# A change to a kernel

A Trainium2 kernel in raw Bass. Each change is traced through the code before it is run; then its result is given, and at the end why.

## The inputs

From the reference program:

~~~python
kernel_name = 'mk_gnn_resnorm_d1_gnn_r8_07de26'
~~~

The reference program's inputs, by name, type and shape:

~~~text
x: float32 [12500, 64]
src: int32 [400000]
dst: int32 [400000]
L0_gnn_w_lin: float32 [64, 64]
L0_gnn_b_lin: float32 [64]
L0_gnn_enc_in_w: float32 [64, 192]
L0_gnn_enc_in_b: float32 [192]
L0_gnn_enc_out_w: float32 [64, 64]
L0_gnn_enc_out_b: float32 [64]
L0_gnn_enc_ff_w: float32 [64, 64]
L0_gnn_enc_ff_b: float32 [64]
L0_gnn_pma_lin_w: float32 [64, 64]
L0_gnn_pma_lin_b: float32 [64]
L0_gnn_pma_seed: float32 [1, 64]
L0_gnn_pma_in_w: float32 [64, 192]
L0_gnn_pma_in_b: float32 [192]
L0_gnn_pma_out_w: float32 [64, 64]
L0_gnn_pma_out_b: float32 [64]
L0_gnn_pma_ff_w: float32 [64, 64]
L0_gnn_pma_ff_b: float32 [64]
L0_gnn_dec_in_w: float32 [64, 192]
L0_gnn_dec_in_b: float32 [192]
L0_gnn_dec_out_w: float32 [64, 64]
L0_gnn_dec_out_b: float32 [64]
L0_gnn_dec_ff_w: float32 [64, 64]
L0_gnn_dec_ff_b: float32 [64]
~~~

## The kernel

This version passes the check below. Parts that the changes do not touch are left out, as marked.

~~~python
from contextlib import ExitStack
import concourse.bass as bass
from concourse import mybir
ALU = mybir.AluOpType
ACT = mybir.ActivationFunctionType
F32 = mybir.dt.float32
I32 = mybir.dt.int32
BF16 = mybir.dt.bfloat16
AX_X = mybir.AxisListType.X
P = 128
D = 64
DEG = 32
QUADS = P // DEG
OCT = 8
PAIRS = OCT // 2
OCTS_PER_IT = P // (QUADS * OCT)
RING = 8
# ... lines 18 to 20 left out
SAMPLES = 1250
SAMPLE_TILES = 10
ROW = 3 * D
# ... lines 24 to 29 stand in the diff
L_NORM = 3
L_ATTEND = 4
# ... lines 32 to 44 left out
AT_SEARCH = -6
AT_STRETCH = -8
AT_SHIFT = -4
AT_ROWS = -15
class Step:
    def __init__(self, group, at, octets):
        self.group, self.at, self.looped, self.octets = group, at, not isinstance(group, int), octets
# ... lines 52 to 54 left out
    def batch(self, lag):
        return self.group * (PERIOD // 2) + (self.at - lag) // 2
    def iteration(self, lag):
# ... lines 58 to 63 stand in the diff
        return self.looped or 0 <= self.at - lag < self.octets
    def has_batch(self, lag):
        return (self.at - lag) % 2 == 0 and (self.looped or 0 <= self.at - lag < self.octets)
    def has_iteration(self, lag):
        return (self.at - lag) % 4 == 0 and (self.looped or 0 <= self.at - lag < self.octets)
def wait(eng, sem, count):
    if isinstance(count, int) and count <= 0:
        return
    eng.wait_ge(sem, count)
def wait_apart(eng, sem, count, passed):
    if isinstance(count, int) and count <= 0:
        return
    eng.wait_ge(sem, count)
    if not isinstance(count, int):
        eng.sem_inc(passed, 1)
def gnn_kernel(nc, a, out):
    x, src, dst = a["x"], a["src"], a["dst"]
    w = {k[len("L0_gnn_"):]: v for k, v in a.items() if k.startswith("L0_gnn_")}
    N, E = x.shape[0], src.shape[0]
    ITS = -(-N // P)
    NPAD = ITS * P
# ... lines 85 to 90 stand in the diff
    assert x.shape[1] == D and SAMPLES * STRIDE == E and STRIDE % DEG == 0 and WIN < 512 and ITS % 2 == 0
    SAMPLE_ROWS = SAMPLES // SAMPLE_TILES
    assert (SAMPLES - 1) // 16 * 16 == SAMPLES - 2 and ITS - (CHUNKS - 1) * CHUNK == 2 and CHUNKS > STAGED
# ... lines 94 to 99 stand in the diff
        return min(max(-(-N // QUADS) - octet * OCT, 0), OCT)
    LOOP_FROM = L_Y + 1
    GROUPS = (OCTETS - LOOP_FROM) // PERIOD - 1
    LOOP_TO = LOOP_FROM + PERIOD * GROUPS
    END = OCTETS + L_Y
    EARLY = (LOOP_TO - 1 - L_Y) // OCTS_PER_IT + 1
    NORM_PARTS = 7
    PARTS = [(EARLY * i // NORM_PARTS, EARLY * (i + 1) // NORM_PARTS) for i in range(NORM_PARTS)] + [(EARLY, ITS)]
    assert LOOP_TO + 1 + 2 * NORM_PARTS < END
    with ExitStack() as ctx:
        def sb(name, shape, dt=F32):
            return ctx.enter_context(nc.sbuf_tensor(name, shape, dt))
        def sem(name):
            return ctx.enter_context(nc.semaphore(name))
        win_table = nc.dram_tensor("win_table", (SAMPLES, 2 * WIN), I32).ap()
        table = nc.dram_tensor("node_table", (N, ROW), F32).ap()
        gathered = sb("gathered", [P, RING, OCT * ROW])
        probs_diag = sb("probs_diag", [P, 2, 2 * OCT, P])
        qT = sb("qT", [P, 4, 512])
        hT = sb("hT", [P, RING, 512])
        h_apart = sb("h_apart", [P, 2, PAIRS, QUADS, 2, DEG])
        h2 = sb("h2", [P, 2, 512])
        xb = sb("xb", [P, 2, 512])
# ... lines 123 to 129 stand in the diff
        share = sb("share", [P, 16])
        idx = sb("idx", [P, 4, DEG], I32)
        count_turned = sb("count_turned", [P, DEG])
        count_slot = sb("count_slot", [P, ITS * DEG])
        rows = sb("rows", [P, ITS, D])
# ... lines 135 to 141 left out
        pool_part = sb("pool_part", [P, 512])
# ... lines 143 to 152 left out
        ident = sb("ident", [P, P])
# ... lines 154 to 157 left out
        iota_j = sb("iota_j", [P, DEG])
# ... lines 159 to 162 left out
        wtab = sb("wtab", [P, ROW])
# ... lines 164 to 181 left out
        samples = sb("samples", [P, SAMPLES])
        sample_i = sb("sample_i", [SAMPLE_ROWS, SAMPLE_TILES], I32)
# ... lines 184 to 196 stand in the diff
        below_bits = sb("below_bits", [P, BITS], I32)
        bit_of = sb("bit_of", [P, BITS], I32)
        count = sb("count", [P, 2, 1])
# ... lines 200 to 205 stand in the diff
        ps_slots = ps_scores.rearrange("p o (t j) -> p o t j", j=DEG)
        ps_iota = ps[:, B_S, 256:256 + DEG]
# ... lines 208 to 211 left out
        ps_samples = psf[:, 5 * 512:5 * 512 + SAMPLES]
# ... lines 213 to 215 left out
        w_tab = sem("w_tab")
        w_tab_pe = sem("w_tab_pe")
        samples_in = sem("samples_in")
        samples_ps = sem("samples_ps")
        samples_sb = sem("samples_sb")
        table_in = sem("table_in")
        out_done = sem("out_done")
        pool_cst = sem("pool_cst")
        pool_zero = sem("pool_zero")
        dve_zero = sem("dve_zero")
        parts_zero = sem("parts_zero")
        dve_chain = sem("dve_chain")
        prep = sem("prep")
# ... lines 229 to 233 left out
        x_turned = sem("x_turned")
        x_copied = sem("x_copied")
# ... lines 236 to 245 stand in the diff
        shifted = sem("shifted")
        count_ok = sem("count_ok")
        counts_read = sem("counts_read")
        g_in = [sem(f"g_in{i}") for i in range(RING)]
        idx_ready = sem("idx_ready")
# ... lines 251 to 299 left out
        ln_inv = sem("ln_inv")
        ln_shifted = sem("ln_shifted")
# ... lines 302 to 307 stand in the diff
            with eng.Fori(0, GROUPS) as group:
                for k in range(PERIOD):
                    body(Step(group, LOOP_FROM + k, OCTETS))
# ... lines 311 to 313 left out
        def vec(name, lo=0, hi=D):
# ... lines 315 to 347 left out
        POOL_CONSTS = 4
        X_PARTS = [(0, 12), (12, 32), (32, 52), (52, 76), (76, FULL)]
        def part_of(m):
            return sum(1 for lo, _ in X_PARTS if lo <= m) - 1 if m < FULL else len(X_PARTS)
        def by_partition(t):
            return t[0:FULL * P].rearrange("(p m) d -> p m d", m=FULL)
        @block.sync
        def _(sp):
            sp.dma_start(sample_i[:, :], dst.rearrange("(p k n) -> p k n", k=SAMPLE_TILES, n=STRIDE)[:, :, 0],
                         allow_slow_non_contiguous=True).then_inc(samples_in, 16)
            sp.wait_ge(dve_zero, 1)
            sp.dma_start(rows[0:LAST, FULL, :], x[N - LAST:N, :]).then_inc(x_in[len(X_PARTS)], 16)
            for i, (lo, hi) in enumerate(X_PARTS):
# ... lines 361 to 380 stand in the diff
                             bass.AP(tensor=edges.tensor, offset=0, ap=[[STRIDE, whole], [1, WIN]])
                             ).then_inc(table_in, 16)
                sp.dma_start(win_table[whole:SAMPLES, c * WIN:(c + 1) * WIN],
# ... lines 384 to 386 left out
            for part, (lo, end) in enumerate(PARTS):
                sp.wait_ge(normed, part + 1)
                hi = min(end, ITS - 1)
                sp.dma_start(by_partition(out)[:, lo:hi, :], rows[:, lo:hi, :]).then_inc(out_done, 16)
                stores += 1
                if end == ITS:
                    sp.dma_start(out[N - LAST:N, :], rows[0:LAST, ITS - 1, :]).then_inc(out_done, 16)
# ... lines 394 to 396 left out
        def _(pool):
            nc.gpsimd.iota(node_i[:, 0:FULL], [[1, FULL]], 0, QUADS * FULL).then_inc(pool_cst, 1)
            nc.gpsimd.iota(node_i[:, FULL:ITS], [[1, 1]], FULL * P, QUADS).then_inc(pool_cst, 1)
            nc.gpsimd.iota(iota_ji[:, :], [[1, DEG]], 0, 0).then_inc(pool_cst, 1)
            nc.gpsimd.memset(ident[:, :], 0.0).then_inc(pool_zero, 1)
            pool.wait_ge(pool_zero, 1)
            def one_where_zero(view, pattern, base, mult=1):
                nc.gpsimd.affine_select(out=view, in_=view, compare_op=ALU.not_equal, fill=1.0, base=base,
                                        pattern=pattern, channel_multiplier=mult).then_inc(pool_cst, 1)
            one_where_zero(ident[:, :], [[-1, P]], 0)
            def gather_windows(u, buffer, at):
                wait_apart(pool, win_idx_ready, u - (DIRECT - 1), pool_passed)
                pool.indirect_dma_start(
                    out=windows[:, buffer, 0:2 * WIN], out_offset=None, in_=win_table,
                    in_offset=bass.IndirectOffsetOnAxis(ap=win_idx[:, at:at + 1], axis=0)).then_inc(win_in[buffer], 16)
            def gather_direct(u):
# ... lines 413 to 433 stand in the diff
                        pool.wait_ge(table_in, 64)
                    at = s.slot(AT_STRETCH, PERIOD) // OCTS_PER_IT
                    gather_windows(s.iteration(AT_STRETCH), at % 2, at)
# ... lines 437 to 442 stand in the diff
                        out=gathered[:, s.slot(0, RING), t * ROW:(t + 1) * ROW], out_offset=None, in_=table,
                        in_offset=bass.IndirectOffsetOnAxis(
                            ap=idx[:, first // DEG, first % DEG + t:first % DEG + t + 1], axis=0),
                    ).then_inc(g_in[s.slot(0, RING)], 16)
# ... lines 447 to 500 stand in the diff
            pe.transpose(ps[0:D, 3, 3 * D:4 * D], d_in[:, 2 * D:3 * D], ident[0:D, 0:D]).then_inc(prep_pe, 1)
            pe.matmul(ps[0:D, 4, 0:1], p_in[:, 0:D], c_("seed"), start=True, stop=True).then_inc(prep_pe, 1)
            pe.matmul(ps[0:D, 4, 1:2], wraw[:, 0:D], c_("b_lin"), start=True, stop=True).then_inc(prep_pe, 1)
            pe.matmul(ps[0:D, 4, 2:3], wraw[:, 2 * D:3 * D], c_("b_lin"), start=True, stop=True).then_inc(prep_pe, 1)
            pe.wait_ge(prep, 1)
            pe.matmul(ps[:, 6, D:D + 1], both(wkT2_), c_("bq1"), start=True, stop=True).then_inc(prep_pe, 1)
            pe.matmul(ps[:, 6, 3 * D:3 * D + 1], both(wo2), c_("bv1"), start=True, stop=True).then_inc(prep_pe, 1)
            pe.matmul(ps[:, 6, 3 * D + 1:3 * D + 2], both(wkT2), c_("qs"), start=True, stop=True).then_inc(prep_pe, 1)
            pe.matmul(ps[:, 6, 3 * D + 2:3 * D + 3], both(wide), c_("bk2"), start=True, stop=True).then_inc(prep_pe, 1)
# ... lines 510 to 512 left out
                      ).then_inc(prep_pe, 1)
            pe.matmul(ps[0:D, 7, 0:D], wv23[:, 0, :], mats["p_out"][:, :], start=True, stop=True).then_inc(prep_pe, 1)
# ... lines 515 to 520 stand in the diff
                    mm = pe.transpose(ps[:, bank, p * P:(p + 1) * P],
                                      gathered[:, s.slot(0, RING), lo:lo + 2 * ROW - 2:3], ident[:, :])
                return mm
            def step(s):
                if s.has(L_ATTEND):
# ... lines 526 to 528 left out
                    for p in range(PAIRS):
                        for h in range(2):
                            lo = (2 * p + h) * ROW + 2
                            mm = pe.matmul(ps[D * h:D * h + D, B_AV, p * P:(p + 1) * P],
# ... lines 533 to 546 left out
                if s.has(L_BACK):
# ... lines 548 to 552 left out
                    for p in range(PAIRS):
                        mm = pe.transpose(ps[:, B_HX, p * P:(p + 1) * P],
                                          xp[:, s.slot(L_BACK, 2), p * P:(p + 1) * P], ident[:, :])
                    mm.then_inc(back_ps, 1)
                    c = s.slot(L_BACK, OCTS_PER_IT)
                    if c == 0:
                        wait(pe, s2_sb, s.iteration(L_BACK))
                    for p in range(PAIRS):
                        mm = pe.matmul(ps_seed[DEG * c:DEG * c + DEG, :], seed_u[:, 6 - 2 * p:38 - 2 * p],
                                       xp[:, s.slot(L_BACK, 2), p * P:(p + 1) * P],
                                       start=(p == 0), stop=(p == PAIRS - 1))
                    mm.then_inc(seed_ps, 1)
# ... lines 565 to 572 stand in the diff
                    wait(pe, h2_sb, s.octet(L_FF - 1))
                    pe.matmul(ps[:, B_FF, :], ff_diag[:, :], h2[:, s.slot(L_FF, 2), :], start=True, stop=True
# ... lines 575 to 581 left out
                if s.has_iteration(L_POOL):
                    wait(pe, weights2_ok, s.iteration(L_POOL) + 1)
                    wait(pe, y_ok, s.iteration(L_POOL))
                    wait(pe, back_sb, s.octet(L_POOL - OCTS_PER_IT))
                    for c in range(OCTS_PER_IT):
                        mm = pe.matmul(ps[DEG * c:DEG * c + DEG, B_POOL, :],
# ... lines 588 to 594 left out
                if s.has_iteration(L_OUT):
                    if s.has_iteration(L_WEIGHTS):
                        wait(pe, weights2_ok, s.iteration(L_WEIGHTS) + 1)
# ... lines 598 to 602 left out
                if s.has_batch(L_SCORES):
                    wait(pe, p_norm, s.batch(L_SCORES))
                    wait(pe, q_sb, s.octet(L_SCORES - 2))
                    wait_apart(pe, h_parted, s.octet(L_SCORES - 2) * 2, pe_passed)
                    if s.has_iteration(L_SCORES):
                        m = s.iteration(L_SCORES)
                        wait_apart(pe, count_ok, m + 1, pe_passed)
                        par = s.slot(L_SCORES, RING) // OCTS_PER_IT
                        pe.matmul(ps_counts[:, 0:QUADS], fold, count_quad[:, par, :], start=True, stop=True)
                        pe.matmul(ps_counts[:, QUADS:QUADS + 1], pool_perm, count[:, par, :], start=True, stop=True)
                    for o in range(2):
                        for p in range(PAIRS):
                            for q in range(QUADS):
                                lo = p * P + DEG * q
                                mm = pe.matmul(
# ... lines 618 to 621 left out
                    mm.then_inc(s_ps, 1)
            def fin_op(s, lag, ready, out_, lhs, rhs):
                wait_apart(pe, ready, s.iteration(lag) + 1, pe_passed)
                if rhs is ident:
                    mm = pe.transpose(out_, lhs[:, :], rhs[0:lhs.shape[0], 0:lhs.shape[0]])
                else:
                    mm = pe.matmul(out_, lhs[:, :], rhs[:, :], start=True, stop=True)
                mm.then_inc(fin_ps, 1)
            steps(pe, step)
        @block.scalar
        def _(act):
            def copy(o, i):
# ... lines 634 to 654 stand in the diff
                    nc.scalar.activation(hid1[:, :], ps_fin[0:D, :], ACT.Identity, bias=c_("b1")).then_inc(hid1_ok, 1)
                if s.has_iteration(L_OUT):
                    wait(act, fin_ps, s.iteration(L_OUT) * 6 + 4)
                    nc.scalar.activation(hid2[:, :], ps_fin[0:D, :], ACT.Identity, bias=c_("b3")).then_inc(hid2_ok, 1)
                if s.has_iteration(L_SEED_T):
                    wait(act, s2_diff, s.iteration(L_SEED_T) + 1)
                    nc.scalar.activation(scores2[:, :], scores2[:, :], ACT.Exp).then_inc(p2_exp, 1)
                if s.has_iteration(L_DEC1):
                    wait(act, fin_ps, s.iteration(L_DEC1) * 6 + 1)
                    copy(pooledT[:, :], ps_fin[0:D, :]).then_inc(pooledT_ok, 1)
# ... lines 665 to 668 left out
                if s.has(0):
# ... lines 670 to 679 left out
                    wait(act, h2_sb, s.octet(RING - 1))
                    copy(hT[:, s.slot(0, RING), :], ps[:, B_HX, :]).then_inc(h_sb, 1)
# ... lines 682 to 686 left out
                if s.has_batch(L_SOFTMAX):
                    wait(act, s_diff, s.batch(L_SOFTMAX) + 1)
# ... lines 689 to 695 stand in the diff
                                     ).then_inc(ln_std, 1)
            steps(act, step)
            deviation(EARLY, ITS, 2)
        @block.vector
        def _(dve):
            V = nc.vector
            chained = [0]
            def link(ins):
                chained[0] += 1
                ins.then_inc(dve_chain, 1)
                dve.wait_ge(dve_chain, chained[0])
# ... lines 707 to 720 stand in the diff
                                       float(-(QUADS * DEG - 1) * FULL * q), None, ALU.add)
            link(last)
            for q in range(QUADS):
                last = V.tensor_scalar(node_f[DEG * q:DEG * q + DEG, FULL:ITS], node_i[DEG * q:DEG * q + DEG, FULL:ITS],
# ... lines 725 to 733 left out
            def weights_done(ins, n):
                ins.then_inc(w_tab, 1)
                dve.wait_ge(w_tab, n)
            dve.wait_ge(w_first, 16 * len(FIRST_LOADS))
            V.tensor_copy(wtab[:, 1:ROW:3], wlin[:, :])
            dve.wait_ge(w_tab_pe, 2)
            V.tensor_copy(wlinT, ps[0:D, 3, 0:D])
            V.tensor_copy(wkT2_[:, 1, :], ps[0:D, 3, D:2 * D])
            weights_done(V.tensor_copy(wkT2_[:, 0, :], ps[0:D, 3, D:2 * D]), 1)
            dve.wait_ge(w_tab_pe, 4)
            for i in range(2):
# ... lines 745 to 765 stand in the diff
                dve.wait_ge(sampled, count)
            def rows_of(u, at):
                count_rows(u, at, u + 1)
                V.tensor_scalar(win_idx[:, at:at + 1], win_row[:, at:at + 1], -1.0, None, ALU.add).then_inc(win_idx_ready, 1)
            def elements_of(u):
                count_rows(u, u % 2, u + 1)
                V.tensor_scalar(win_first[:, u:u + 1], win_row[:, u % 2:u % 2 + 1], -1.0, float(STRIDE), ALU.add, ALU.mult
                                ).then_inc(win_first_ok, 1)
# ... lines 774 to 787 stand in the diff
                V.tensor_scalar(flags[1][:, :], dst_win, node, None, ALU.is_lt, ALU.add, accum_out=below[:, :]
                                ).then_inc(found, 1)
                V.tensor_scalar(flags[2][:, :], dst_win, node, None, ALU.is_le, ALU.add, accum_out=upto[:, :]
                                ).then_inc(found, 1)
                dve.wait_ge(found, u * 2 + 2)
                V.tensor_copy(below_i[:, :], below[:, :]).then_inc(found_int, 1)
                V.tensor_scalar(count[:, h, :], upto[:, :], below[:, :], float(DEG), ALU.subtract, ALU.min
                                ).then_inc(found_int, 1)
                dve.wait_ge(found_int, u * 2 + 2)
                V.tensor_tensor(below_bits[:, :], below_i[:, :].broadcast_to((P, BITS)), bit_of[:, :], ALU.bitwise_and
                                ).then_inc(bits_ok, 1)
                V.tensor_scalar(count_quad[:, h, :], quad_of[:, :], count[:, h, :], None, ALU.mult).then_inc(count_ok, 1)
                V.transpose(count_turned[:, :], count[:, h, :].broadcast_to((P, DEG))).then_inc(bits_ok, 1)
                wait_apart(dve, bits_ok, u * 2 + 2, dve_passed)
                V.tensor_copy(count_slot[:, bass.ds(u * DEG, DEG)], count_turned[:, :])
            def shift(u, buffer, bits):
                src_win = windows[:, buffer, WIN:2 * WIN + DEG]
                for b in bits:
                    far = min((1 << b) - 1, WIN - (1 << b)) + DEG
                    V.copy_predicated(src_win[:, 0:far], below_bits[:, b:b + 1].broadcast_to((P, far)),
                                      src_win[:, 1 << b:(1 << b) + far]).then_inc(shifted, 1)
                    wait_apart(dve, shifted, u * BITS + (BITS - b), dve_passed)
            def index_of(buffer, at):
# ... lines 811 to 844 stand in the diff
                V.tensor_copy(t, mats["enc_out"][:, :])
            for i in range(2):
# ... lines 847 to 862 left out
            link(V.tensor_tensor(c_("b1"), c_("b1"), c_("seed"), ALU.add))
            for t, n in ((ff_diag, P), (mats["p_ff"], D), (mats["d_ff"], D)):
# ... lines 865 to 873 stand in the diff
                if s.has_batch(L_SOFTMAX):
                    n = s.batch(L_SOFTMAX)
                    dve.wait_ge(s_ps, n + 1)
                    V.tensor_tensor(
                        empty[:, :].rearrange("p (o t j) -> p o t j", o=2, j=DEG),
                        ps_iota.unsqueeze(1).unsqueeze(1).broadcast_to((P, 2, OCT, DEG)),
                        count_slot[:, bass.ds(n * 16, 16)].rearrange("p (o t) -> p o t", o=2).unsqueeze(3).broadcast_to(
                            (P, 2, OCT, DEG)), ALU.is_ge).then_inc(mask_ok, 1)
# ... lines 882 to 938 left out
                part = -1 if s.looped else s.at - (LOOP_TO + 1)
                if part == 0:
                    moments(0, EARLY, 0)
                part = part // 2 - 1 if part % 2 == 0 and part // 2 <= NORM_PARTS else -1
# ... lines 943 to 990 left out
                if s.has_iteration(L_POOL):
                    m = s.iteration(L_POOL)
                    dve.wait_ge(pool_ps, m + 1)
                    V.tensor_tensor(pool_part[:, :].rearrange("p (t d) -> p t d", d=D),
                                    ps[:, B_POOL, :].rearrange("p (t d) -> p t d", d=D),
                                    tile_of[:, :].unsqueeze(2).broadcast_to((P, OCT, D)), ALU.mult
                                    ).then_inc(pool_own, 1)
                    dve.wait_ge(pool_own, m + 1)
                    wait(dve, fin_ps, m * 6 - 5 if s.looped or m > 0 else 0)
                    V.tensor_reduce(pooled[:, :], pool_part[:, :].rearrange("p (t d) -> p d t", d=D), AX_X, ALU.add
                                    ).then_inc(pooled_ok, 1)
# ... lines 1002 to 1017 stand in the diff
                for q in range(first, last):
                    lo = DEG * q
                    V.transpose(probs_diag[lo:lo + DEG, s.slot(L_NORM, 4) // 2, :, lo:lo + DEG],
                                pr[lo:lo + DEG, :].rearrange("p (t j) -> p t j", j=DEG)).then_inc(p_diag, 1)
            def out_rows(s):
                m = s.iteration(L_OUT)
                if s.has_iteration(L_WEIGHTS):
                    dve.wait_ge(seedT_ps, s.iteration(L_WEIGHTS) + 1)
# ... lines 1026 to 1044 left out
            def moments(lo, hi, before):
                dve.wait_ge(stats_ok, hi)
                mean, half, var = (lnv[:, i, lo:hi] for i in range(3))
# ... lines 1048 to 1057 left out
            def by_row(part, i):
                lo, hi = PARTS[part]
                return lnv[:, i, lo:hi].unsqueeze(2).broadcast_to((P, hi - lo, D))
            def norm_shift(part):
                lo, hi = PARTS[part]
                if lo in (0, EARLY):
                    first, last = (0, EARLY) if lo == 0 else (EARLY, ITS)
# ... lines 1065 to 1068 left out
            def norm_scale(part):
                lo, hi = PARTS[part]
# ... lines 1071 to 1092 left out
~~~

## The check

Each version is built for the chip and then run in the instruction-level simulator with its race detector on. The run must end, and the outputs must be finite and agree with the reference within bounds. A version can fail by a data race, a semaphore race, a deadlock, NaN or inf, wrong values, a read of memory that it has not written, or a refusal by the build. The simulator fills memory that was never written with NaN and refuses most reads of bytes that still belong to an earlier tile. The race detector takes semaphore waits and drains, with what follows from them, as order. Queue order serves between TensorE's matmuls and transposes, except in the row-tile case below; on another engine it does not order a compute instruction's write after an earlier compute instruction's read, whatever the distance. It also counts as data races, when nothing orders them, two engines on one PSUM bank and 32-partition quadrant, reads included; two matmuls from different row tiles of one tiling mode into one bank and quadrant; and two Pool instructions in which different Q7 cores both read or both write the same 16 partitions, the cores being counted from each operand's start partition. A wait on an engine's compute instruction covers its earlier compute instructions. Most reads of SBUF or PSUM bytes last written under another tensor's name are refused, padding included.

## Change 1, to the kernel above

~~~diff
--- before.py
+++ after.py
@@ -24,6 +24,8 @@
 CHUNK = 4
 STAGED = 16
 DIRECT = 4
+FILLED = 3
+DIRECT_BUFFER = (0, 1, 2, 0)
 PERIOD = 16
 L_SCORES = 1
 L_SOFTMAX = 2
@@ -58,6 +60,8 @@
         return self.group * (PERIOD // 4) + (self.at - lag) // 4
     def round(self, lag):
         return self.group * (PERIOD // RING) + (self.at - lag) // RING
+    def period(self, lag):
+        return self.group + (self.at - lag) // PERIOD
     def slot(self, lag, n):
         return (self.at - lag) % n
     def has(self, lag):
@@ -85,6 +89,7 @@
     LAST = N - (ITS - 1) * P
     FULL = ITS - 1
     CHUNKS = -(-ITS // CHUNK)
+    FILLS = 2 * FILLED
     OCTETS = -(-N // (QUADS * OCT))
     STRIDE = E // SAMPLES
     WIN = STRIDE + DEG
@@ -94,6 +99,20 @@
     assert STAGED * CHUNK * ROW == RING * OCT * ROW
     BITS = 9
     SHIFTS = 6
+    FILL_AFTER = (13, 16, 19, 22)
+    ITEMS = [item for c in range(CHUNKS)
+             for item in [("chunk", c)] + [("fill", f) for f, at in enumerate(FILL_AFTER) if at == c]]
+    AHEAD = len(ITEMS)
+    ITEMS += [("fill", f) for f in range(len(FILL_AFTER), FILLS)]
+    def pairs_in(i):
+        kind, n = ITEMS[i]
+        return (min((n + 1) * CHUNK, ITS) - n * CHUNK) // 2 if kind == "chunk" else CHUNK // 2
+    def place_of(i):
+        kind, n = ITEMS[i]
+        return n if kind == "fill" or n < STAGED else STAGED // 2 + (n - STAGED) % (STAGED // 2)
+    def kept_from(i):
+        kind, n = ITEMS[i]
+        return n if kind == "fill" else n - STAGED // 2 if n >= STAGED else None
     def tiles_of(octet):
         if not isinstance(octet, int):
             return OCT
@@ -123,7 +142,7 @@
         xp = sb("xp", [P, 2, 512])
         xp_rows = sb("xp_rows", [P, RING, 512])
         empty = sb("empty", [P, 512])
-        consts = sb("consts", [P, 512])
+        consts = sb("consts", [P, 2 * P])
         probs = sb("probs", [P, 2, 512])
         top = sb("top", [P, 16])
         total = sb("total", [P, 16])
@@ -184,13 +203,13 @@
         sample_f = sb("sample_f", [SAMPLE_ROWS, SAMPLE_TILES])
         sample_diag = xp_rows[0:SAMPLE_ROWS, :, :].rearrange("p s n -> p (s n)")[
             :, 24 * D:24 * D + SAMPLES].rearrange("p (k r) -> p k r", k=SAMPLE_TILES)
-        ones = sb("ones", [SAMPLE_ROWS, P])
-        flags = [sb(f"flags{i}", [P, n]) for i, n in enumerate((SAMPLES, WIN, WIN))]
+        ones = pool_part[0:SAMPLE_ROWS, 0:P]
+        flags = [sb(f"flags{i}", [P, n], BF16) for i, n in enumerate((SAMPLES, WIN, WIN))]
         win_row = sb("win_row", [P, 4])
         win_idx = sb("win_idx", [P, 4], I32)
         win_first = sb("win_first", [P, DIRECT])
         win_elem = sb("win_elem", [P, DIRECT], I32)
-        windows = sb("windows", [P, 2, 2 * WIN + DEG], I32)
+        windows = sb("windows", [P, 3, 2 * WIN + DEG], I32)
         below = sb("below", [P, 1])
         below_i = sb("below_i", [P, 1], I32)
         upto = sb("upto", [P, 1])
@@ -200,6 +219,7 @@
         count_quad = sb("count_quad", [P, 2, QUADS])
         staged = gathered[:, :, :].rearrange("p s n -> p (s n)").rearrange("p (c n) -> p c n", c=STAGED)
         turned = qT[:, 0:2, 0:2 * P]
+        x_slots = hT[:, RING // 2:RING, :].rearrange("p s n -> p (s n)")
         ps = ctx.enter_context(nc.psum_tensor("ps", [P, 8, 512], F32))
         B_Q, B_HX, B_S, B_AV, B_FF, B_POOL, B_SEED = 0, 1, 2, 4, 5, 6, 7
         ps_scores = ps[:, B_S:B_S + 2, :].rearrange("p o n -> p (o n)").rearrange("p (o n) -> p o n", o=2)[:, :, 0:256]
@@ -236,10 +256,11 @@
         tab_ps = sem("tab_ps")
         tab_even = sem("tab_even")
         tab_odd = sem("tab_odd")
-        tab_out = [sem(f"tab_out{i}") for i in range(-(-CHUNKS // 8))]
+        tab_out = [sem(f"tab_out{i}") for i in range(-(-CHUNKS // 4))]
+        x_got = [sem(f"x_got{i}") for i in range(FILLS)]
         samples_read = sem("samples_read")
         x_in = [sem(f"x_in{i}") for i in range(6)]
-        win_in = [sem(f"win_in{i}") for i in range(2)]
+        win_in = [sem(f"win_in{i}") for i in range(3)]
         found = sem("found")
         found_int = sem("found_int")
         bits_ok = sem("bits_ok")
@@ -302,6 +323,9 @@
         normed = sem("normed")
         pe_passed, pool_passed, dve_passed = sem("pe_passed"), sem("pool_passed"), sem("dve_passed")
         block = ctx.enter_context(nc.Block())
+        def gathers_of(s, lag, tiles):
+            first = 1 if s.slot(lag, RING) < FILLED else 0
+            return s.round(lag) * (16 * OCT) + (16 * tiles - 16 * OCT * first)
         def steps(eng, body):
             for t in range(LOOP_FROM):
                 body(Step(0, t, OCTETS))
@@ -361,20 +385,20 @@
                 sp.dma_start(rows[:, lo:hi, :], by_partition(x)[:, lo:hi, :]).then_inc(x_in[i], 16)
             sp.wait_ge(dve_zero, 2)
             later = WEIGHT_LOADS + DIAG_LOADS
-            for c in range(CHUNKS):
-                for d_, s_ in later[c::CHUNKS]:
+            for i, (kind, c) in enumerate(ITEMS):
+                if kind == "fill":
+                    continue
+                for d_, s_ in later[c:12 * len(later):12] if c < 12 else []:
                     sp.dma_start(d_, s_).then_inc(w_in, 16)
-                sp.wait_ge(tab_even, c + 1)
-                sp.wait_ge(tab_odd, c + 1)
+                sp.wait_ge(tab_even, i + 1)
+                sp.wait_ge(tab_odd, i + 1)
+                chunk = staged[:, place_of(i), :]
                 if c < CHUNKS - 1:
                     sp.dma_start(by_partition(table)[:, c * CHUNK:(c + 1) * CHUNK, :],
-                                 staged[:, c % STAGED, :].rearrange("p (m n) -> p m n", m=CHUNK)
-                                 ).then_inc(tab_out[c // 8], 16)
+                                 chunk.rearrange("p (m n) -> p m n", m=CHUNK)).then_inc(tab_out[c // 4], 16)
                 else:
-                    sp.dma_start(by_partition(table)[:, FULL - 1, :], staged[:, c % STAGED, 0:ROW]
-                                 ).then_inc(tab_out[c // 8], 16)
-                    sp.dma_start(table[N - LAST:N, :], staged[0:LAST, c % STAGED, ROW:2 * ROW]
-                                 ).then_inc(tab_out[c // 8], 16)
+                    sp.dma_start(by_partition(table)[:, FULL - 1, :], chunk[:, 0:ROW]).then_inc(tab_out[c // 4], 16)
+                    sp.dma_start(table[N - LAST:N, :], chunk[0:LAST, ROW:2 * ROW]).then_inc(tab_out[c // 4], 16)
             whole = (SAMPLES - 1) // 16 * 16
             for c, edges in enumerate((dst, src)):
                 sp.dma_start(win_table[0:whole, c * WIN:(c + 1) * WIN],
@@ -413,21 +437,27 @@
                 pool.wait_ge(win_elem_ready, u + 1)
                 for c, edges in enumerate((dst, src)):
                     pool.indirect_dma_start(
-                        out=windows[:, u % 2, c * WIN:(c + 1) * WIN], out_offset=None,
+                        out=windows[:, DIRECT_BUFFER[u], c * WIN:(c + 1) * WIN], out_offset=None,
                         in_=edges.rearrange("(n o) -> n o", o=1),
-                        in_offset=bass.IndirectOffsetOnAxis(ap=win_elem[:, u:u + 1], axis=0)).then_inc(win_in[u % 2], 16)
-            for u in range(2):
+                        in_offset=bass.IndirectOffsetOnAxis(ap=win_elem[:, u:u + 1], axis=0)).then_inc(win_in[DIRECT_BUFFER[u]], 16)
+            nc.gpsimd.memset(probs_diag[:, :, :, :], 0.0).then_inc(parts_zero, 1)
+            nc.gpsimd.memset(h_apart[:, :, :, :, :, :], 0.0).then_inc(parts_zero, 1)
+            for u in range(3):
                 gather_direct(u)
+            pool.wait_ge(idx_ready, 1)
+            for t in range(FILLED * OCT):
+                pool.indirect_dma_start(
+                    out=x_slots[:, t * D:(t + 1) * D], out_offset=None, in_=x,
+                    in_offset=bass.IndirectOffsetOnAxis(ap=idx[:, 0, t:t + 1], axis=0)).then_inc(x_got[t // CHUNK], 16)
             for i in range(len(tab_out)):
-                stored = 2 if i == len(tab_out) - 1 else 8
+                stored = 2 if i == len(tab_out) - 1 else 4
                 pool.wait_ge(tab_out[i], 16 * stored)
             def step(s):
                 if not s.has(0):
                     return
-                if not s.looped and s.at in (0, 12 + AT_STRETCH):
-                    u = 2 + (s.at > 0)
-                    pool.wait_ge(idx_ready, u - 1)
-                    gather_direct(u)
+                if not s.looped and s.at == 12 + AT_STRETCH:
+                    pool.wait_ge(idx_ready, 2)
+                    gather_direct(3)
                 if s.has_iteration(AT_STRETCH) and (s.looped or s.at >= 16 + AT_STRETCH):
                     wait_apart(pool, idx_ready, s.iteration(AT_STRETCH) - 1, pool_passed)
                     if not s.looped and s.at == 16 + AT_STRETCH:
@@ -437,6 +467,8 @@
                 wait_apart(pool, av_ps, s.octet(RING - 1), pool_passed)
                 if s.has_iteration(0):
                     wait_apart(pool, idx_ready, s.iteration(0) + 1, pool_passed)
+                if not s.looped and s.at < FILLED:
+                    return
                 first = s.slot(0, PERIOD) * OCT
                 for t in range(tiles_of(s.octet(0))):
                     pool.indirect_dma_start(
@@ -447,54 +479,64 @@
             steps(pool, step)
         @block.tensor
         def _(pe):
+            flat = sample_diag[:, :, :].rearrange("p k r -> p (k r)")
+            def spread(lo, hi):
+                pe.matmul(ps_samples[:, lo:hi], ones, flat[:, lo:hi], start=True, stop=True).then_inc(samples_ps, 1)
+            def both(t):
+                return t.rearrange("p a b -> p (a b)")
+            pe.wait_ge(samples_sb, 1)
+            spread(0, 512)
             pe.wait_ge(w_first, 16 * len(FIRST_LOADS))
             pe.wait_ge(pool_cst, POOL_CONSTS)
             pe.transpose(ps[0:D, 3, 0:D], wlin[0:D, :], ident[0:D, 0:D]).then_inc(w_tab_pe, 1)
             pe.transpose(ps[0:D, 3, D:2 * D], wraw[:, D:2 * D], ident[0:D, 0:D]).then_inc(w_tab_pe, 1)
+            spread(512, 1024)
             pe.wait_ge(w_tab, 1)
             pe.matmul(ps[0:D, 4, 0:D], wraw[:, 0:D], wlinT, start=True, stop=True).then_inc(w_tab_pe, 1)
             pe.matmul(ps[0:D, 4, D:2 * D], wraw[:, 2 * D:3 * D], wlinT, start=True, stop=True).then_inc(w_tab_pe, 1)
+            spread(1024, SAMPLES)
             pe.wait_ge(w_tab, 2)
-            def both(t):
-                return t.rearrange("p a b -> p (a b)")
             pe.matmul(ps[:, 3, 2 * D:3 * D], both(wqT2), wkT2_[:, 0, :], start=True, stop=True).then_inc(w_tab_pe, 1)
             pe.matmul(ps[:, 3, 3 * D:4 * D], both(wvT2), mats["enc_out"][:, :], start=True, stop=True
                       ).then_inc(w_tab_pe, 1)
-            pe.wait_ge(samples_sb, 1)
-            flat = sample_diag[:, :, :].rearrange("p k r -> p (k r)")
-            for lo in range(0, SAMPLES, 512):
-                hi = min(lo + 512, SAMPLES)
-                pe.matmul(ps_samples[:, lo:hi], ones[:, :], flat[:, lo:hi], start=True, stop=True
-                          ).then_inc(samples_ps, 1)
-            def turn_x(c):
-                last = min((c + 1) * CHUNK, ITS)
-                for i in sorted({part_of(m) for m in range(c * CHUNK, last)}):
-                    pe.wait_ge(x_in[i], 16)
-                wait(pe, x_copied, c - 1)
-                for k in range((last - c * CHUNK) // 2):
-                    m = c * CHUNK + 2 * k
-                    mm = pe.transpose(ps[:, c % 2, k * P:(k + 1) * P],
-                                      rows[:, m:m + 2, :].rearrange("p m d -> p (m d)"), ident[:, :])
+            def turn_x(i):
+                kind, n = ITEMS[i]
+                wait(pe, x_copied, i - 1)
+                if kind == "fill":
+                    pe.wait_ge(x_got[n], 16 * CHUNK)
+                    for k in range(CHUNK // 2):
+                        lo = (CHUNK * n + 2 * k) * D
+                        mm = pe.transpose(ps[:, i % 2, k * P:(k + 1) * P], x_slots[:, lo:lo + 2 * D], ident[:, :])
+                else:
+                    last = min((n + 1) * CHUNK, ITS)
+                    for part in sorted({part_of(m) for m in range(n * CHUNK, last)}):
+                        pe.wait_ge(x_in[part], 16)
+                    for k in range((last - n * CHUNK) // 2):
+                        m = n * CHUNK + 2 * k
+                        mm = pe.transpose(ps[:, i % 2, k * P:(k + 1) * P],
+                                          rows[:, m:m + 2, :].rearrange("p m d -> p (m d)"), ident[:, :])
                 mm.then_inc(x_turned, 1)
-            turn_x(0)
-            for c in range(CHUNKS):
-                if c + 1 < CHUNKS:
-                    turn_x(c + 1)
-                if c == 0:
-                    pe.wait_ge(w_tab, 3)
-                pe.wait_ge(x_copied, c + 1)
-                wait(pe, tab_even, c - 1)
-                wait(pe, tab_odd, c - 1)
-                if c == 1:
-                    pe.wait_ge(samples_read, 1)
-                for k in range((min((c + 1) * CHUNK, ITS) - c * CHUNK) // 2):
-                    for h in range(2):
-                        mm = pe.matmul(ps[:, 4 + c % 2 - 2 * h, k * ROW:(k + 1) * ROW],
-                                       turned[D * h:D * h + D, c % 2, k * P:(k + 1) * P],
-                                       wtab[D * h:D * h + D, :], start=True, stop=True)
-                mm.then_inc(tab_ps, 1)
-            pe.wait_ge(tab_even, CHUNKS)
-            pe.wait_ge(tab_odd, CHUNKS)
+            def rows_made(lo, hi):
+                turn_x(lo)
+                for i in range(lo, hi):
+                    if i + 1 < hi:
+                        turn_x(i + 1)
+                    if i == 0:
+                        pe.wait_ge(w_tab, 3)
+                    pe.wait_ge(x_copied, i + 1)
+                    wait(pe, tab_even, i - 1)
+                    wait(pe, tab_odd, i - 1)
+                    if i == 1:
+                        pe.wait_ge(samples_read, 1)
+                    for k in range(pairs_in(i)):
+                        for h in range(2):
+                            mm = pe.matmul(ps[:, 4 + i % 2 - 2 * h, k * ROW:(k + 1) * ROW],
+                                           turned[D * h:D * h + D, i % 2, k * P:(k + 1) * P],
+                                           wtab[D * h:D * h + D, :], start=True, stop=True)
+                    mm.then_inc(tab_ps, 1)
+            rows_made(0, AHEAD)
+            pe.wait_ge(tab_even, AHEAD)
+            pe.wait_ge(tab_odd, AHEAD)
             pe.wait_ge(w_in, ALL_WEIGHTS)
             pe.transpose(ps[0:D, 3, D:2 * D], p_in[:, D:2 * D], ident[0:D, 0:D]).then_inc(prep_pe, 1)
             pe.transpose(ps[0:D, 3, 2 * D:3 * D], p_in[:, 2 * D:3 * D], ident[0:D, 0:D]).then_inc(prep_pe, 1)
@@ -515,6 +557,9 @@
             pe.matmul(ps[0:D, 7, D:2 * D], wv23[:, 1, :], mats["d_out"][:, :], start=True, stop=True
                       ).then_inc(prep_pe, 1)
             pe.wait_ge(prep, 2)
+            rows_made(AHEAD, len(ITEMS))
+            pe.wait_ge(tab_even, len(ITEMS))
+            pe.wait_ge(prep, 3)
             def turn(s, c, bank):
                 for p in range(PAIRS):
                     lo = 2 * p * ROW + c
@@ -565,8 +610,12 @@
                 if s.has(0):
                     wait(pe, q_sb, s.octet(0))
                     landed = tiles_of(s.octet(0))
-                    if landed:
-                        pe.wait_ge(g_in[s.slot(0, RING)], s.round(0) * (16 * OCT) + 16 * landed)
+                    if not s.looped and s.at < FILLED:
+                        filled = ITEMS.index(("fill", 2 * s.at + 1)) + 1
+                        pe.wait_ge(tab_even, filled)
+                        pe.wait_ge(tab_odd, filled)
+                    elif landed:
+                        pe.wait_ge(g_in[s.slot(0, RING)], gathers_of(s, 0, landed))
                     turn(s, 0, B_Q).then_inc(q_ps, 1)
                 if s.has(L_FF):
                     wait(pe, xp_sb, s.octet(L_FF))
@@ -634,21 +683,24 @@
                 return nc.scalar.activation(o, i, ACT.Copy)
             for d_, s_ in FIRST_LOADS:
                 act.dma_start(d_, s_).then_inc(w_first, 16)
-            def turned_x(c):
-                width = P * (min((c + 1) * CHUNK, ITS) - c * CHUNK) // 2
-                act.wait_ge(x_turned, c + 1)
-                wait(act, tab_ps, c - 1)
-                copy(turned[:, c % 2, 0:width], ps[:, c % 2, 0:width]).then_inc(x_copied, 1)
-            turned_x(0)
-            for c in range(CHUNKS):
-                if c + 1 < CHUNKS:
-                    turned_x(c + 1)
-                pairs = (min((c + 1) * CHUNK, ITS) - c * CHUNK) // 2
-                act.wait_ge(tab_ps, c + 1)
-                if c >= STAGED:
-                    act.wait_ge(tab_out[(c - STAGED) // 8], 16 * 8)
-                copy(staged[:, c % STAGED, :].rearrange("p (k h n) -> p k h n", k=2, h=2)[:, 0:pairs, 0, :],
-                     ps[:, 4 + c % 2, 0:pairs * ROW].rearrange("p (k n) -> p k n", k=pairs)).then_inc(tab_even, 1)
+            def turned_x(i):
+                width = P * pairs_in(i)
+                act.wait_ge(x_turned, i + 1)
+                wait(act, tab_ps, i - 1)
+                copy(turned[:, i % 2, 0:width], ps[:, i % 2, 0:width]).then_inc(x_copied, 1)
+            def rows_even(lo, hi):
+                turned_x(lo)
+                for i in range(lo, hi):
+                    if i + 1 < hi:
+                        turned_x(i + 1)
+                    act.wait_ge(tab_ps, i + 1)
+                    if kept_from(i) is not None:
+                        act.wait_ge(tab_out[kept_from(i) // 4], 16 * 4)
+                    copy(staged[:, place_of(i), :].rearrange("p (k h n) -> p k h n", k=2, h=2)[:, 0:pairs_in(i), 0, :],
+                         ps[:, 4 + i % 2, 0:pairs_in(i) * ROW].rearrange("p (k n) -> p k n", k=pairs_in(i))
+                         ).then_inc(tab_even, 1)
+            rows_even(0, AHEAD)
+            rows_even(AHEAD, len(ITEMS))
             def step(s):
                 if s.has_iteration(L_DEC2):
                     wait(act, fin_ps, s.iteration(L_DEC2) * 6 + 2)
@@ -689,7 +741,7 @@
                     nc.scalar.activation(ps_scores, ps_scores, ACT.Exp).then_inc(p_exp, 1)
                 if not s.looped and s.at == LOOP_TO + 2:
                     deviation(0, EARLY, 1)
-            act.wait_ge(parts_zero, 1)
+            act.wait_ge(parts_zero, 2)
             def deviation(lo, hi, n):
                 act.wait_ge(ln_ok, 5 * n)
                 nc.scalar.activation(lnv[:, 3, lo:hi], lnv[:, 2, lo:hi], ACT.Sqrt, bias=eps[:, 0:1], scale=1.0
@@ -707,14 +759,21 @@
             V.memset(rows[:, FULL, :], 0.0).then_inc(dve_zero, 1)
             V.memset(ff_diag[:, :], 0.0)
             V.memset(pma_diag[:, :], 0.0).then_inc(dve_zero, 1)
-            V.memset(ones[:, :], 1.0)
+            V.memset(ones, 1.0)
+            dve.wait_ge(pool_cst, POOL_CONSTS)
+            dve.wait_ge(samples_in, 16)
+            link(V.tensor_copy(sample_f[:, :], sample_i[:, :]))
+            V.tensor_tensor(sample_diag[:, :, :],
+                            ident[0:SAMPLE_ROWS, 0:SAMPLE_ROWS].unsqueeze(1).broadcast_to(
+                                (SAMPLE_ROWS, SAMPLE_TILES, SAMPLE_ROWS)),
+                            sample_f[:, :].unsqueeze(2).broadcast_to((SAMPLE_ROWS, SAMPLE_TILES, SAMPLE_ROWS)),
+                            ALU.mult).then_inc(samples_sb, 1)
             V.memset(consts[:, :], 0.0)
             V.memset(windows[:, :, 2 * WIN:2 * WIN + DEG], 0)
             for b in range(BITS):
                 V.memset(bit_of[:, b:b + 1], 1 << b)
             V.memset(seed_u[:, :], 0.0)
             V.memset(eps[:, :], EPS)
-            dve.wait_ge(pool_cst, POOL_CONSTS)
             V.tensor_copy(iota_j[:, :], iota_ji[:, :])
             for q in range(QUADS):
                 last = V.tensor_scalar(node_f[DEG * q:DEG * q + DEG, :], node_i[DEG * q:DEG * q + DEG, :],
@@ -745,21 +804,14 @@
                 V.tensor_copy(wqT2[:, i, :], ps[0:D, 4, 0:D])
                 last = V.tensor_copy(wvT2[:, i, :], ps[0:D, 4, D:2 * D])
             weights_done(last, 2)
-            dve.wait_ge(w_tab_pe, 6)
-            V.tensor_scalar(wtab[:, 0:ROW:3], ps[:, 3, 2 * D:3 * D], D ** -0.5, None, ALU.mult)
-            weights_done(V.tensor_copy(wtab[:, 2:ROW:3], ps[:, 3, 3 * D:4 * D]), 3)
-            dve.wait_ge(samples_in, 16)
-            link(V.tensor_copy(sample_f[:, :], sample_i[:, :]))
-            V.tensor_tensor(sample_diag[:, :, :],
-                            ident[0:SAMPLE_ROWS, 0:SAMPLE_ROWS].unsqueeze(1).broadcast_to(
-                                (SAMPLE_ROWS, SAMPLE_TILES, SAMPLE_ROWS)),
-                            sample_f[:, :].unsqueeze(2).broadcast_to((SAMPLE_ROWS, SAMPLE_TILES, SAMPLE_ROWS)),
-                            ALU.mult).then_inc(samples_sb, 1)
             dve.wait_ge(samples_ps, 3)
             last = V.tensor_copy(samples[:, :], ps_samples)
             last.then_inc(samples_read, 1)
             dve.wait_ge(samples_read, 1)
             link(V.memset(samples[:, 0:1], -1.0))
+            dve.wait_ge(w_tab_pe, 6)
+            V.tensor_scalar(wtab[:, 0:ROW:3], ps[:, 3, 2 * D:3 * D], D ** -0.5, None, ALU.mult)
+            weights_done(V.tensor_copy(wtab[:, 2:ROW:3], ps[:, 3, 3 * D:4 * D]), 3)
             def count_rows(u, h, count):
                 V.tensor_scalar(flags[0][:, :], samples[:, :], node_f[:, bass.ds(u, 1)], None, ALU.is_lt, ALU.add,
                                 accum_out=win_row[:, h:h + 1]).then_inc(sampled, 1)
@@ -774,14 +826,17 @@
                 dve.wait_ge(win_first_ok, u + 1)
                 V.tensor_scalar(win_elem[:, u:u + 1], win_first[:, u:u + 1], float(E - WIN), None, ALU.min
                                 ).then_inc(win_elem_ready, 1)
-            def landed(u, half):
-                direct = 2 if not isinstance(half, int) else min(half + 1, 2)
-                dve.wait_ge(win_in[u], half * 16 + (16 + 16 * direct))
-            def search(u, h, buffer, at):
-                count_edges(u, h, buffer)
-                shift(u, buffer, range(BITS - 1, SHIFTS - 1, -1))
-                shift(u, buffer, range(SHIFTS - 1, -1, -1))
-                index_of(buffer, at)
+            def direct_landed(u):
+                b = DIRECT_BUFFER[u]
+                dve.wait_ge(win_in[b], 32 * DIRECT_BUFFER[0:u + 1].count(b))
+            def landed(s):
+                u = s.iteration(AT_SEARCH)
+                if not s.looped and u < DIRECT:
+                    direct_landed(u)
+                    return DIRECT_BUFFER[u]
+                b = s.slot(AT_SEARCH, RING) // OCTS_PER_IT
+                dve.wait_ge(win_in[b], s.round(AT_SEARCH) * 16 + (32 * DIRECT_BUFFER.count(b) - 16))
+                return b
             def count_edges(u, h, buffer):
                 dst_win = windows[:, buffer, 0:WIN]
                 node = node_f[:, bass.ds(u, 1)]
@@ -811,34 +866,33 @@
                 src_win = windows[:, buffer, WIN:2 * WIN + DEG]
                 V.transpose(idx[:, at, :], src_win[:, 0:DEG]).then_inc(idx_ready, 1)
             elements_of(0)
-            def table_odd(c):
-                pairs = (min((c + 1) * CHUNK, ITS) - c * CHUNK) // 2
-                dve.wait_ge(tab_ps, c + 1)
-                if c >= STAGED:
-                    dve.wait_ge(tab_out[(c - STAGED) // 8], 16 * 8)
-                V.tensor_copy(staged[:, c % STAGED, :].rearrange("p (k h n) -> p k h n", k=2, h=2)[:, 0:pairs, 1, :],
-                              ps[:, 2 + c % 2, 0:pairs * ROW].rearrange("p (k n) -> p k n", k=pairs)
+            def table_odd(i):
+                dve.wait_ge(tab_ps, i + 1)
+                if kept_from(i) is not None:
+                    dve.wait_ge(tab_out[kept_from(i) // 4], 16 * 4)
+                V.tensor_copy(staged[:, place_of(i), :].rearrange("p (k h n) -> p k h n", k=2, h=2)[:, 0:pairs_in(i), 1, :],
+                              ps[:, 2 + i % 2, 0:pairs_in(i) * ROW].rearrange("p (k n) -> p k n", k=pairs_in(i))
                               ).then_inc(tab_odd, 1)
-            for c in range(CHUNKS):
-                table_odd(c)
-                if c in (2, 4, 6):
-                    elements_of(c // 2)
-                if c == 8:
-                    landed(0, 0)
-                    search(0, 0, 0, 0)
-                if c == 12:
-                    landed(1, 0)
-                    search(1, 1, 1, 1)
-                if c == 16:
-                    V.memset(probs_diag[:, :, :, :], 0.0)
-                if c == 18:
-                    V.memset(h_apart[:, :, :, :, :, :], 0.0).then_inc(parts_zero, 1)
+            for i in range(AHEAD):
+                table_odd(i)
+                if i in (1, 3, 10):
+                    elements_of((1, 3, 10).index(i) + 1)
+                if i in (6, 12):
+                    u = i // 6 - 1
+                    direct_landed(u)
+                    count_edges(u, u, u)
+                if i in (7, 13):
+                    u = i // 6 - 1
+                    shift(u, u, range(BITS - 1, SHIFTS - 1, -1))
+                if i in (8, 14):
+                    u = i // 6 - 1
+                    shift(u, u, range(SHIFTS - 1, -1, -1))
+                    index_of(u, u)
             marked = [0]
             def mark(ins):
                 marked[0] += 1
                 ins.then_inc(prep, 1)
                 dve.wait_ge(prep, marked[0])
-            V.tensor_copy(ps_iota, iota_j[:, :])
             dve.wait_ge(w_in, ALL_WEIGHTS)
             dve.wait_ge(prep_pe, 6)
             for t in (wo2[:, 0, :], wo2[:, 1, :]):
@@ -865,9 +919,15 @@
                 V.tensor_tensor(t[:, :], t[:, :], ident[0:n, 0:n], ALU.add)
             V.tensor_copy(mats["wvo2"][:, :], ps[0:D, 7, 0:D])
             mark(V.tensor_tensor(mats["wvo3"][:, :], ps[0:D, 7, D:2 * D], ident[0:D, 0:D], ALU.add))
+            for i in range(AHEAD, len(ITEMS)):
+                table_odd(i)
+            dve.wait_ge(tab_odd, len(ITEMS))
+            mark(V.tensor_copy(ps_iota, iota_j[:, :]))
+            dve.wait_ge(parts_zero, 2)
             def by_slot(ap):
                 return ap.rearrange("p (t j) -> p t j", j=DEG)
             iota_slots = iota_j[:, :].unsqueeze(1).broadcast_to((P, 2, DEG))
+            searched = [0]
             def step(s):
                 if s.has_iteration(L_Y):
                     y_rows(s)
@@ -1002,16 +1062,15 @@
                 if s.has_iteration(AT_SEARCH) and (s.looped or s.at >= 8 + AT_SEARCH):
                     u = s.iteration(AT_SEARCH)
                     par = s.slot(AT_SEARCH, RING) // OCTS_PER_IT
-                    landed(par, s.round(AT_SEARCH))
-                    count_edges(u, par, par)
-                    shift(u, par, range(BITS - 1, SHIFTS - 1, -1))
+                    searched[0] = landed(s)
+                    count_edges(u, par, searched[0])
+                    shift(u, searched[0], range(BITS - 1, SHIFTS - 1, -1))
                 if s.has_iteration(AT_SHIFT) and (s.looped or s.at >= 8 + AT_SHIFT):
-                    par = s.slot(AT_SHIFT, RING) // OCTS_PER_IT
-                    shift(s.iteration(AT_SHIFT), par, range(SHIFTS - 1, -1, -1))
+                    shift(s.iteration(AT_SHIFT), searched[0], range(SHIFTS - 1, -1, -1))
                     for lag in (12, 11, 10, 9):
                         if s.has(lag):
-                            dve.wait_ge(g_in[s.slot(lag, RING)], s.round(lag) * (16 * OCT) + 16 * OCT)
-                    index_of(par, s.slot(AT_SHIFT, PERIOD) // OCTS_PER_IT)
+                            wait(dve, g_in[s.slot(lag, RING)], gathers_of(s, lag, OCT))
+                    index_of(searched[0], s.slot(AT_SHIFT, PERIOD) // OCTS_PER_IT)
                 if s.has_iteration(AT_ROWS) and (s.looped or s.at >= 4 * DIRECT + AT_ROWS):
                     rows_of(s.iteration(AT_ROWS), s.slot(AT_ROWS, PERIOD) // OCTS_PER_IT)
             def to_diagonal(s, pr, first, last):
~~~

### Trace

1. The diff in order.
 - Constants: `FILLED = 3`, `DIRECT_BUFFER = (0, 1, 2, 0)`, `FILLS` = 6, and `ITEMS`, which interleaves chunks with fills.
 - SBUF: `consts` halves, `ones` becomes a view of `pool_part`, `flags` become BF16, `windows` gets a third buffer, and `x_slots` aliases `hT` slots 4 to 7.
 - Semaphores: `tab_out` counts by 4 chunks; `x_got` has 6, `win_in` has 3.
 - SP: stores follow item numbers and weight loads spread over 12 chunks.
 - Pool: takes over the two memsets, issues three direct windows, gathers x rows for octets 0 to 2, and skips their table gathers.
 - PE, ACT, DVE: sample matmuls move earlier, the table loop runs over items, and `ps_iota` is written later.
 - DVE: `landed` and `searched` select the window buffer.

2. Sizes. `CHUNKS` is not printed as a number. `ITS` is 2 above a multiple of 4, and `FULL` exceeds 76. The old `stored = 2` for the last group of 8 chunks needs `CHUNKS` to be 1 modulo 8, so 25 fits (`ITS` 98). Then `tab_out` has 7 groups: six of 4 stores, and one with chunk 24's two stores. `stored = 2` and `4` match.

3. Items: chunk 13 is i=13, fill 0 is 14, chunk 16 is 17, fill 1 is 18, fill 3 is 26, chunk 24 is 28. `AHEAD` is 29 and fills 4 and 5 are 29 and 30. Places: chunk 16 goes to 8, chunk 23 to 15, chunk 24 to 8 again. Chunk 16 waits `tab_out[2]` at 64, chunk 24 waits `tab_out[4]`, fill 4 waits `tab_out[1]`. Each names the group holding the previous occupant, so reuse is covered.

4. Do the fills land in the right slots? Place f holds 768 floats and a ring slot 1536, so fills 2s and 2s+1 form slot s. `x_slots` tile t uses `idx[:, 0, t:t + 1]` for t below 24, the indices that octets 0 to 2 would have used. 24·64 = 1536 columns fit in 2048. Bank and half assignment is that of the chunks, and multiplying gathered x by `wtab` gives the table rows.

5. Can start-up deadlock? Pool needs `win_elem_ready` 3, produced by `elements_of(0)` and the calls at i=1 and 3. `idx_ready` 1 comes from i=8, after `win_in[0]` reaches 32. The first fill is needed at i=14. DVE needs nothing from Pool that waits on a later item, so there is no cycle.

6. Samples. PE writes banks 5, 6 and 7 and signals three times. DVE waits for 3 before reading, while w_tab work uses banks 3 and 4. Item 1 writes bank 5 only after `samples_read`, and bank 3 only after `w_tab` 3 was waited at item 0. DVE's `samples_ps` wait also covers the reads of `ones` before `pool_part` is rewritten.

7. Moved memsets: DVE and ACT each wait `parts_zero` 2, so writers of `probs_diag` and `h_apart` follow both. `ps_iota` in bank 2 is written after `tab_odd` 31 and PE waits `prep` 3. PE's item writes in that bank have been consumed by then.

8. `g_in`: in slots 0 to 2 round 1 gives 128 + 16·tiles − 128, the first gather there. Slot 3 is unchanged. At DVE step 12, `gathers_of` for octets 0 to 2 gives 0. Is `idx[:, 0]` still being read? `x_got` was waited by PE, whose result reaches DVE through `tab_ps`, so these reads are finished.

9. Windows. Direct u=0,1,2,3 use buffers 0,1,2,0. `gather_direct(3)` is at Pool step 4 after `pool.wait_ge(idx_ready, 2)`. Window 0 was finished at `idx_ready` 1, so its own write into buffer 0 is safe. `direct_landed(3)` waits 64 on `win_in[0]`.

10. What writes buffer 0 next? Window 4: `s.at >= 16 + AT_STRETCH` is step 8, and `at = s.slot(AT_STRETCH, PERIOD) // OCTS_PER_IT` is (8+8)%16//4 = 0, so `at % 2` is buffer 0. DVE agrees: at step 10 `landed` gives (10+6)%8//4 = 0 and a count of 2·16 + 48 = 80.

11. Which waits guard that write? `wait_apart(pool, idx_ready, s.iteration(AT_STRETCH) - 1, pool_passed)` has iteration 4, hence count 3. This covers windows 0, 1 and 2 only. Under the former parity, window 2 lived in buffer 0, so 3 was exactly sufficient. Now window 3 lives there, and its `index_of` supplies count 4.

12. When is window 3 used? DVE runs `count_edges` and the large shifts at step 6, and the small shifts and transpose at step 8. Count 3 comes from window 2 at DVE step 4. `win_idx_ready` is asked for 4 − 3 = 1, given by `rows_of(4)` at DVE step 1. `table_in` 64 concerns DRAM loads.

13. Could another Pool wait close it? `wait_apart(pool, av_ps, s.octet(RING - 1), pool_passed)` becomes 1 at step 8, but it stands after `gather_windows`. Step 4 asks `idx_ready` 2. None covers DVE steps 6 to 8. Nor does Pool wait for `win_in[0]` at 64. The Trainium skill's DMA page ("Two DMAs through the same engine are not ordered") makes the completion semaphore the available order.

14. Consequence: window 4's gather can write `windows[:, 0, 0:2 * WIN]` while window 3 is being shifted there. Its 16 increments also go to `win_in[0]`. Window 5 goes to buffer 1 with `idx_ready` 4, past window 1, and is clean.

15. Remaining: BF16 flags hold only 0 and 1 while `accum_out` is an F32 column. The layout inside `consts` is left out, so its halving cannot be settled. `hT` slots 4 to 7 are rewritten by ACT only after the fill transposes that `x_turned` covered.

16. Forecast: the unordered reuse of `windows` buffer 0 by window 4 against window 3 exists on every run, since no wait orders them. The shared count on `win_in[0]` is the secondary candidate. A data race is the expected first report.

Verdict before the run: it fails with a data race (chance of passing: 4 in 100).

### Result

The version failed with a data race.

~~~text
RaceCondition: Single-core race (core 0)
READ(windows) without proper synchronization with prior op WRITE(windows) that updates win_in0 to 80, but this READ only waited on win_in0 >= 64. The prior op is SDMA packets on SWDGE queue 0 (qPoolDynamic) engines 0,1,2,3,4,5,6,7,8,9,10,11,12,13,14,15 (#72 on engine 0).
Prior Instruction I-436 :  PL DMACopy out=[dt.int32@windows_set:[[2208, 128], [1, 704]]] in=[dt.int32@win_table_set:[[704, 1250], [1, 704]], dt.int32@win_idx_set:[[4, 128], [1, 1]], R[Pool_last_index_434]] queue=qPoolDynamic mode=Copy oob_is_err=True cce_op=AluOpType.bypass single_packet=False ant_dge_precooked=False  update:S[win_in0]+=16
Current Instruction I-7224 : DVE TensorScalarPtr wait:S[win_in0]>=64 out=[dt.bfloat16@flags1_set:[[352, 128], [1, 352]], dt.float32@below_set:[[1, 128], [1, 1]]] in=[dt.int32@windows_set:[[2208, 128], [1, 352]], dt.float32@node_f_set+3:[[98, 128], [1, 1]]] op0=AluOpType.is_lt reverse0=False op1=AluOpType.add reverse1=False apply_transpose=False is_tensor_scalar_addr=False is_scalar_tensor_tensor=False is_tensor_tensor_scan=False negate_second_output=False  update:S[found]++1
~~~

## Trying a fix

Steps 11 to 14 found this: I-436 is window 4's gather taking win_in0 to 80, and I-7224 is window 3's count_edges, which waited for 64. Window 3 needs buffer 1, the parity that idx_ready 2 and later u - 1 already guard, without delaying Pool.

~~~diff
--- before.py
+++ after.py
@@ -26,5 +26,5 @@
 DIRECT = 4
 FILLED = 3
-DIRECT_BUFFER = (0, 1, 2, 0)
+DIRECT_BUFFER = (0, 1, 2, 1)
 PERIOD = 16
 L_SCORES = 1
~~~

Window 3 follows window 1 in buffer 1 behind idx_ready 2; window 4 finds buffer 0 free; window 5 waits for idx_ready 4, which window 3 supplies. The counts follow: 64 on win_in1 for window 3, 48 on win_in0 for window 4, 80 on win_in1 for window 5. These counts are all reached and no wait is added, so no deadlock is. A second fault hidden behind this one, such as in the halved consts, remains the risk. Chance of passing: 84 in 100.

The patched version passed the check.

The pass confirms that, with window 3 in buffer 1, the existing waits order every reuse and the counts of 64, 48 and 80 are met; the patched version was not run on a chip. It is a cure: two accesses that nothing ordered no longer share a buffer. No wait is added and nothing of the change is given up: three buffers remain, and buffer 2 serves window 2 alone.

## Why change 1 failed

The deciding rule comes from the check and the code: a reuse of a buffer by a DMA, when the buffer's last reader is a compute instruction, has to be ordered, by a wait or an explicit drain or by what follows from them, after the old data has landed and its last reader is done. Before the change, buffers alternated by parity, so a count one below the window number always covered the window two earlier. A chip could be harmed (not run), since the gather may overwrite edges still being searched. Between the writes of window 3's DMAs and window 4's, the Trainium skill's DMA page gives the completion semaphore as the order; against the search on DVE, it would be `idx_ready` at 4, which the gather of window 4 does not wait for.

The trace in hindsight. The forecast was right. Steps 10 to 12 decided it, and step 13 excluded the other Pool waits. The message confirms the 64 of step 9, the 80 of step 10, and `ITS` 98, which step 2 only inferred. In the patched version windows 3 and 4 count on different semaphores. Step 15 left the halved `consts` open because its layout is not printed; the patched version keeps that size and passes, which settles it for the check.

To carry over. When a buffer map for the first trips is changed but a later loop keeps its own parity, list the last user of each buffer at the handover and check that the existing reuse wait, or another wait before the write, covers that user and not merely the one before it.
